# A change to a kernel

A Trainium2 kernel in raw Bass. Each change is traced through the code before it is run; then its result is given, and at the end why.

## The inputs

The reference program's inputs, by name, type and shape:

~~~text
x: float32 [4, 256, 256]
ctx_2048: float32 [4, 256, 256]
mask_Bx1xS2_ff0: float32 [4, 1, 256]
mask_BxSxS2_ff0: float32 [4, 256, 256]
L0_attn_Wq: float32 [256, 3072]
L0_attn_Wkv_a: float32 [256, 128]
L0_attn_kv_norm_w: float32 [64]
L0_attn_Wkv_b: float32 [64, 4096]
L0_attn_Wo: float32 [2048, 256]
L0_ffn_W: float32 [256, 256]
L0_ffn_gate_w: float32 [8, 256]
L0_ffn_A: float32 [8, 16, 256]
L0_ffn_B: float32 [8, 256, 16]
L1_attn_Wq: float32 [256, 2048]
L1_attn_Wk: float32 [256, 128]
L1_attn_Wv: float32 [256, 128]
L1_attn_Wo: float32 [2048, 256]
L1_xattn_Wq: float32 [256, 256]
L1_xattn_bq: float32 [256]
L1_xattn_Wkv: float32 [256, 512]
L1_xattn_bkv: float32 [512]
L1_xattn_Wp: float32 [256, 256]
L1_xattn_bp: float32 [256]
L1_ffn_lut: float32 [16]
L1_ffn_gate_idx: int32 [688, 256]
L1_ffn_up_idx: int32 [688, 256]
L1_ffn_down_idx: int32 [256, 688]
L2_attn_pre_norm_w: float32 [256]
L2_attn_w_a: float32 [256, 256]
L2_attn_w_i: float32 [256, 256]
L2_attn_w_v: float32 [256, 256]
L2_attn_out_proj_w: float32 [256, 256]
L2_attn_decay_bias: float32 [256]
L2_attn_ffn_norm_w: float32 [256]
L2_attn_w_gate_up: float32 [256, 2048]
L2_attn_w_down: float32 [1024, 256]
L2_xattn_w: float32 [256]
L2_xattn_u: float32 [256]
L2_ffn_gate_w: float32 [1024, 256]
L2_ffn_gate_b: float32 [1024]
L2_ffn_val_w: float32 [1024, 256]
L2_ffn_val_b: float32 [1024]
L2_ffn_out_w: float32 [256, 1024]
L2_ffn_out_b: float32 [256]
L3_attn_w_qkv: float32 [256, 768]
L3_attn_b_qkv: float32 [768]
L3_attn_w_out: float32 [256, 256]
L3_attn_b_out: float32 [256]
L3_xattn_wq: float32 [256, 256]
L3_xattn_bq: float32 [256]
L3_xattn_wk: float32 [256, 256]
L3_xattn_bk: float32 [256]
L3_xattn_wv: float32 [256, 256]
L3_xattn_bv: float32 [256]
L3_xattn_wo: float32 [256, 256]
L3_xattn_bo: float32 [256]
L3_ffn_W1: float32 [7, 256, 256]
L3_ffn_Wg: float32 [7, 256, 256]
L3_ffn_W2: float32 [7, 256, 256]
L3_ffn_Ws1: float32 [256, 256]
L3_ffn_Wsg: float32 [256, 256]
L3_ffn_Ws2: float32 [256, 256]
L3_ffn_gate_w: float32 [256, 7]
L3_ffn_gate_b: float32 [7]
L3_ffn_biases: float32 [7]
~~~

## The kernel

This version passes the check below. Parts that the changes do not touch are left out, as marked.

~~~python
import math
import numpy as np
import concourse.bass as bass
from concourse import mybir
from concourse.alu_op_type import AluOpType as ALU
ACT = mybir.ActivationFunctionType
AX = mybir.AxisListType
F32 = mybir.dt.float32
BF16 = mybir.dt.bfloat16
F16 = mybir.dt.float16
I16 = mybir.dt.int16
I32 = mybir.dt.int32
U32 = mybir.dt.uint32
P = 128
NB, S, D = 4, 256, 256
TB = S // P
# ... lines 17 to 19 left out
H = 16
# ... lines 21 to 28 left out
HD = D // H
# ... lines 30 to 37 left out
HG, GROUPS = 4, H // 4
UNITS = GROUPS * NB * 2
# ... lines 40 to 43 left out
    def up(self, *key):
        self.n += self.step
        if key:
            self.at[key] = self.n
        return self.sem, self.step
# ... lines 49 to 52 left out
def emit(programs, meet):
    asked = {p: next(p) for p in programs}
    while asked:
        moved = False
        for p in list(asked):
            while p in asked and asked[p] is not MEET and tuple(asked[p][1:]) in asked[p][0].at:
# ... lines 59 to 64 left out
        if asked and all(x is MEET for x in asked.values()):
# ... lines 66 to 72 left out
        if not moved:
            raise RuntimeError(str([(p.__name__, x if x is MEET else (x[0].sem.name, x[1:])) for p, x in asked.items()]))
# ... lines 75 to 88 left out
    def take(self, cols, dt=F32):
        words = cols if dt in (F32, I32, U32) else -(-cols // 2)
        r = self.region[:, self.at:self.at + words]
        self.at += words
        assert self.at <= self.region.shape[1], (self.at, self.region.shape)
        return r if dt == F32 else r.bitcast(dt)
# ... lines 95 to 98 left out
def build(nc, d, out):
# ... lines 100 to 106 left out
    banks = [Bank(x[:, c * 512:(c + 1) * 512]) for x in pair for c in range(2)] + [Bank(x) for x in rest_]
# ... lines 108 to 136 left out
    def views(n):
        ar = Cut(arena_a if n in (0, 3, 6, 9, 11) else arena_b)
        if n == 0:
            W["wkva"], W["knw"], W["rope_c"], W["rope_s"] = ar.take(KH * 128), ar.take(LORA), ar.take(TB * HR), ar.take(TB * HR)
            W["wq0"], W["wfo"], W["tri"], W["otb0"] = ar.take(KH * H * 128), ar.take(8 * D), ar.take(P, BF16), ar.take(1024)
            tmp = Cut(arena_b)
            W["wkb"], W["wqn"], W["wvb"], W["wo0"] = tmp.take(H * LORA), tmp.take(H * D), tmp.take(H * LORA), tmp.take(H * D)
# ... lines 144 to 163 left out
        if n == 9:
            W["wqkv9"], W["bqkv9"], W["wo9"], W["bo9"] = ar.take(KH * 3 * D), ar.take(3 * D), ar.take(GROUPS * D), ar.take(D)
# ... lines 166 to 182 left out
    def load(n):
        up = loaded[n].up if n in loaded else None
        if n == 0:
# ... lines 186 to 189 left out
            sp.dma_start(W["wq0"].rearrange("p (g k c) -> p g k c", g=GROUPS, k=KH)[:, :, :, 256:512],
                         d["L0_wrope"].rearrange("p (g k c) -> p g k c", g=GROUPS, k=KH)).then_inc(*up())
# ... lines 192 to 248 left out
    ts, vs, as_, gs = signal("tensor_steps"), signal("vector_steps"), signal("scalar_steps"), signal("gpsimd_steps")
# ... lines 250 to 256 left out
    def rsqrt(dst, src, tmp):
        v.wait_ge(*vs.now())
        v.tensor_scalar(dst.bitcast(I32), src.bitcast(I32), -0.5, float(0x5F3759DF), ALU.mult, ALU.add).then_inc(*vs.up())
        for _ in range(3):
            v.wait_ge(*vs.now())
            v.scalar_tensor_tensor(tmp, dst, -0.5, dst, ALU.mult, ALU.mult).then_inc(*vs.up())
            v.wait_ge(*vs.now())
            v.tensor_tensor(tmp, tmp, src, ALU.mult).then_inc(*vs.up())
            v.wait_ge(*vs.now())
            v.scalar_tensor_tensor(dst, tmp, 1.5, dst, ALU.add, ALU.mult).then_inc(*vs.up())
# ... lines 267 to 285 left out
    def norm_scalar(s, nf, bank_of=None):
        nm = tiny[:, 0:8]
        a.wait_ge(*(yield vs, s, "scale"))
        for b in range(NB):
            i = 2 * b + 1
            a.activation(nf[:, i * D:(i + 1) * D], x[:, i * D:(i + 1) * D], ACT.Identity,
                         scale=rs[:, i:i + 1], bias=nm[:, i:i + 1]).then_inc(*normed_a.up(s, b))
            if bank_of and b % 2:
                a.wait_ge(*(yield turned, s, b))
                a.copy(*copied_t(b, banks[bank_of(b)].f)).then_inc(*xt_a.up(s, b))
# ... lines 296 to 319 left out
        for _ in range(n):
# ... lines 321 to 352 left out
    def some(steps, n):
        for _ in range(n):
            answer = None
            while True:
# ... lines 357 to 360 left out
                if asks is None:
# ... lines 362 to 364 left out
    q_in_psum, q_t_v, q_t_a = signal("q_turned"), signal("q_t_by_vector"), signal("q_t_by_scalar")
    scored, neg_max, exped = signal("scores"), signal("negated_maxima"), signal("exponentials")
    p_in_psum, p_t_v, p_t_a = signal("probabilities_turned"), signal("probabilities_t_by_vector"), signal("probabilities_t_by_scalar")
    mixed, normed_o = signal("values_mixed"), signal("heads_normed")
    o_in_psum, o_t_v, o_t_a = signal("heads_turned"), signal("heads_t_by_vector"), signal("heads_t_by_scalar")
    out_made, out_added = signal("output_products"), signal("outputs_added")
    SCORE_BANKS = [banks[2], banks[3], banks[7]]
    class Attention:
        def __init__(self, s, dt, dv, scale, causal, outs=None, q_cols=0, depth=2):
# ... lines 374 to 379 left out
            self.oc = [w.take(TB * HG * dv) for _ in range(2)] if outs is None else outs
# ... lines 381 to 393 left out
    def mix_tensor(A, n, v_of):
        _, b, p, m = unit(n)
# ... lines 396 to 403 left out
        ins.then_inc(*mixed.up(A.s, n))
    def mix_vector(A, n, o4):
        _, b, p, m = unit(n)
# ... lines 407 to 412 left out
        v.wait_ge(*(yield mixed, A.s, n))
# ... lines 414 to 425 left out
    def probability_turns_vector(A, n):
        c = len(A.blocks) * P
        v.wait_ge(*(yield p_in_psum, A.s, n, 0))
        if n >= 2:
            v.wait_ge(*(yield mixed, A.s, n - 2))
        v.tensor_copy(A.pt[2 * n % 4][:, 0:c], banks[4].f[:, 0:c]).then_inc(*p_t_v.up(A.s, n))
    def probability_turns_scalar(A, n):
        c = len(A.blocks) * P
        a.wait_ge(*(yield p_in_psum, A.s, n, 1))
        if n >= 2:
            a.wait_ge(*(yield mixed, A.s, n - 2))
        a.copy(A.pt[(2 * n + 1) % 4][:, 0:c], banks[5].f[:, 0:c]).then_inc(*p_t_a.up(A.s, n))
# ... lines 438 to 455 left out
    def exponentials_scalar(A, n, src_of=score_bank):
        k = n % 2
        for hh in range(2):
# ... lines 459 to 464 left out
            for i in range(TB):
                c = slice(A.ko[i], A.ko[i] + A.kw[i])
                ins = a.activation(e[:, c], src[:, c], ACT.Exp, bias=A.mx[k][:, 2 * hh + i:2 * hh + i + 1], scale=A.scale,
# ... lines 468 to 470 left out
    def sums_vector(A, n):
        v.wait_ge(*(yield exped, A.s, n, 1))
        if n >= 2:
            v.wait_ge(*(yield shared, A.s, n - 2, 1))
        v.reciprocal(A.rl[n % 2], A.ls[n % 2]).then_inc(*vs.up(A.s, "sums", n))
# ... lines 476 to 491 left out
    def heads_tensor(A, n, moves):
        t.wait_ge(*(yield p_t_v, A.s, n))
        t.wait_ge(*(yield p_t_a, A.s, n))
        if n:
            t.wait_ge(*(yield o_t_v, A.s, n - 1))
        for out_, lhs_t, rhs, first, last in moves:
            ins = t.matmul(out_, lhs_t, rhs, start=first, stop=last)
        ins.then_inc(*mixed.up(A.s, n))
    def heads_vector(A, n, dst, src):
        v.wait_ge(*(yield mixed, A.s, n))
        if n >= 4:
            v.wait_ge(*(yield out_made, A.s, n // 2 - 2))
        v.tensor_copy(dst, src).then_inc(*o_t_v.up(A.s, n))
    def heads_product_tensor(A, m, blocks, weight):
# ... lines 506 to 508 left out
        t.wait_ge(*(yield o_t_v, A.s, 2 * m + 1))
        for i in range(TB):
            ins = products(t, y.f[:, i * D:(i + 1) * D], [(o[:, i * P:(i + 1) * P], weight(m // 4, j)) for j, o in enumerate(blocks)])
        ins.then_inc(*out_made.up(A.s, m))
    def heads_product_vector(A, m):
        b = m % 4
        v.wait_ge(*(yield out_made, A.s, m))
# ... lines 516 to 518 left out
    def l0_attention():
# ... lines 520 to 523 left out
        qb = [c2.take(TB * HG * P) for _ in range(2)]
# ... lines 525 to 530 left out
        wq = W["wq0"].rearrange("p (g k c) -> p g k c", g=GROUPS, k=KH)
        A = Attention(s, F32, LORA, (NOPE + ROPE) ** -0.5, True, outs=(), q_cols=512, depth=3)
        ot = [[W["otb0"][:, (2 * i + p) * S:(2 * i + p + 1) * S] for p in range(2)] for i in range(2)]
# ... lines 534 to 541 left out
        def tensor():
# ... lines 543 to 557 left out
            for gg in range(GROUPS):
# ... lines 559 to 562 left out
                for i in range(HG):
                    h = gg * HG + i
# ... lines 565 to 572 left out
                for i in range(HG):
                    h, hh = gg * HG + i, i % 2
# ... lines 575 to 578 left out
            for n in range(UNITS + 8):
# ... lines 580 to 589 left out
                if 0 <= n - 2 < UNITS:
# ... lines 591 to 597 left out
                    turns(t, id_f, [(bank.f[:, (hh * TB + i) * P:(hh * TB + i + 1) * P],
                                     qb[b % 2][:, i * 512 + (2 * p + hh) * P:i * 512 + (2 * p + hh + 1) * P])
                                    for hh in range(2) for i in range(TB)]).then_inc(*q_in_psum.up(s, u))
# ... lines 601 to 614 left out
                if 0 <= n - 8 and n % 2 == 0:
                    m = (n - 8) // 2
                    yield from heads_product_tensor(A, m, ot[m % 2], lambda g_, j: W["wfo"][:, g_ * 512 + j * D:g_ * 512 + (j + 1) * D])
            yield MEET
            yield MEET
        def vector():
# ... lines 621 to 643 left out
            for n in range(UNITS + 8):
                if 0 <= n - 4 < UNITS:
                    yield from sums_vector(A, n - 4)
                if 0 <= n - 6 < UNITS:
                    u = n - 6
                    yield from heads_vector(A, u, ot[u // 2 % 2][u % 2], banks[6].f[:, 0:S])
                if n < UNITS and n % 2 == 0:
                    _, b, _, m = unit(n)
                    q = qb[b % 2].rearrange("p (t h c) -> p t h c", t=TB, h=HG)
                    for i in range(TB):
# ... lines 654 to 657 left out
                        cos, sin = rc[:, i:i + 1, :].broadcast_to([P, HG, HR]), rsn[:, i:i + 1, :].broadcast_to([P, HG, HR])
# ... lines 659 to 664 left out
                if 0 <= n - 2 < UNITS and n % 2:
                    u = n - 2
                    v.wait_ge(*(yield q_in_psum, s, u))
# ... lines 668 to 670 left out
                if 0 <= n - 5 < UNITS:
                    yield from probability_turns_vector(A, n - 5)
# ... lines 673 to 682 left out
        def scalar():
# ... lines 684 to 690 left out
            for b in range(NB):
                a.wait_ge(*(yield ts, s, "kt", b))
                a.copy(kt_[:, b * S:(b + 1) * S], banks[6 + b % 2].f[:, 0:S]).then_inc(*as_.up(s, "kt", b))
            for gg in range(GROUPS):
                a.wait_ge(*(yield ts, s, "wq", gg))
                a.copy(wq[:, gg, :, 0:256], banks[gg % 2].f.rearrange("p (k c) -> p k c", k=KH)).then_inc(*as_.up(s, "wq", gg))
                a.wait_ge(*(yield ts, s, "wo", gg))
                a.copy(W["wfo"][:, gg * 512:(gg + 1) * 512], banks[2 + gg % 2].f).then_inc(*as_.up(s, "wo", gg))
            yield MEET
            for n in range(UNITS + 8):
                if n < UNITS and n % 2 == 0:
                    _, b, _, m = unit(n)
                    q = qb[b % 2].rearrange("p (t h c) -> p t h c", t=TB, h=HG)
                    for i in range(TB):
                        a.wait_ge(*(yield q_made, s, m, i))
                        if m >= 2 and i == 0:
                            a.wait_ge(*(yield q_in_psum, s, 2 * (m - 2) + 1))
                        a.copy(q[:, i, :, 0:LORA], A.bank01["q", m, i].f[:, 0:256].rearrange("p (h c) -> p h c", c=LORA)).then_inc(*q_lora.up(s, m, i))
                if 0 <= n - 2 < UNITS and n % 2 == 0:
                    u = n - 2
                    a.wait_ge(*(yield q_in_psum, s, u))
                    if u >= 2:
                        a.wait_ge(*(yield scored, s, u - 2, 1))
                    a.copy(A.qt[u % 2], A.bank01["qt", u].f).then_inc(*q_t_a.up(s, u))
                if 0 <= n - 5 < UNITS:
                    yield from probability_turns_scalar(A, n - 5)
# ... lines 717 to 720 left out
        def gpsimd():
# ... lines 722 to 735 left out
            for n in range(UNITS + 8):
                if n < UNITS and n % 2 == 0:
                    _, b, _, m = unit(n)
                    q = qb[b % 2].rearrange("p (t h c) -> p t h c", t=TB, h=HG)
# ... lines 740 to 782 left out
    def l0_cross():
# ... lines 784 to 799 left out
        def vector():
# ... lines 801 to 810 left out
            v.wait_ge(*(yield gs, s, "bias"))
# ... lines 812 to 817 left out
        def scalar():
            yield from norm_scalar(s, nf)
            for b in range(NB):
                a.wait_ge(*(yield turned, s, b))
                a.copy(xqt.rearrange("p (k c) -> p k c", k=KH)[:, :, b * S:(b + 1) * S],
                       banks[b].h[:, 0:KH * S].rearrange("p (k c) -> p k c", k=KH)).then_inc(*xt_a.up(s, b))
            yield MEET
        def gpsimd():
# ... lines 826 to 830 left out
            g.tensor_tensor(x3, x3, W["bias1"].rearrange("p (b o c) -> p b o c", b=NB, o=1).broadcast_to([P, NB, TB, D]),
                            ALU.add).then_inc(*gs.up(s, "bias"))
# ... lines 833 to 847 left out
    def gates_vector(G_, s):
# ... lines 849 to 865 left out
        if G_.biases is not None:
# ... lines 867 to 896 left out
    def l0_ffn():
# ... lines 898 to 954 left out
        def scalar():
            yield from norm_scalar(s, nf, low)
            yield from gates_scalar(G_, s)
            for b in range(NB):
# ... lines 959 to 961 left out
                a.copy(hwt[b % 2], banks[b % 2].f[:, 0:TB * P]).then_inc(*as_.up(s, "hwt", b))
# ... lines 963 to 969 left out
    def l1_attention():
# ... lines 971 to 974 left out
        qb = [c2.take(TB * HG * HD1) for _ in range(2)]
        A = Attention(s, F32, HD1, HD1 ** -0.5, False, outs=(), depth=3)
        ot = [[big_a[:, (4 * i + h) * S:(4 * i + h + 1) * S] for h in range(HG)] for i in range(2)]
# ... lines 978 to 984 left out
        def tensor():
# ... lines 986 to 999 left out
            for n in range(UNITS + 6):
                if 0 <= n - 4 < UNITS:
                    yield from heads_tensor(A, n - 4, head_moves(n - 4))
                if n < UNITS and n % 2 == 0:
                    gg, b, _, m = unit(n)
                    for hp in range(HG // 2):
# ... lines 1006 to 1027 left out
                if 0 <= n - 6 and n % 2 == 0:
                    m = (n - 6) // 2
                    yield from heads_product_tensor(A, m, ot[m % 2], lambda g_, j: W["wo3"][:, g_ * 1024 + j * D:g_ * 1024 + (j + 1) * D])
            yield MEET
            yield MEET
        def vector():
# ... lines 1034 to 1039 left out
            for n in range(UNITS + 6):
                if 0 <= n - 2 < UNITS:
                    yield from sums_vector(A, n - 2)
# ... lines 1043 to 1045 left out
                if 0 <= n - 3 < UNITS:
                    yield from probability_turns_vector(A, n - 3)
# ... lines 1048 to 1057 left out
        def scalar():
            yield from norm_scalar(s, nf, low)
            for b in range(NB):
                a.wait_ge(*(yield ts, s, "k", b))
                a.copy(kt[:, b * S:(b + 1) * S], banks[6 + b % 2].f[:, 0:S]).then_inc(*as_.up(s, "k", b))
            yield MEET
            for n in range(UNITS + 6):
                if n < UNITS and n % 2 == 0:
                    _, b, _, m = unit(n)
                    for hp in range(HG // 2):
# ... lines 1068 to 1070 left out
                        a.copy(qb[b % 2][:, hp * 512:(hp + 1) * 512], A.bank01["q", m, hp].f).then_inc(*q_lora.up(s, m, hp))
                if 0 <= n - 3 < UNITS:
                    yield from probability_turns_scalar(A, n - 3)
# ... lines 1074 to 1097 left out
    def l1_cross():
# ... lines 1099 to 1122 left out
        def heads(r):
            return r.rearrange("p (h c) -> p h c", c=HD)
        def each(r):
            return bcast(r.rearrange("p (h o) -> p h o", o=1), HD)
# ... lines 1127 to 1132 left out
        def tensor():
# ... lines 1134 to 1169 left out
            for n in range(N + 7):
# ... lines 1171 to 1180 left out
                if 0 <= n - 7 < N:
# ... lines 1182 to 1186 left out
                    products(t, banks[6 + h % 2].f[:, i * HD:(i + 1) * HD],
                             [(pt[u % 6][:, j * P:(j + 1) * P], vi[:, h * HD + j * D:h * HD + j * D + HD]) for j in range(NT)]).then_inc(*mixed.up(s, u))
# ... lines 1189 to 1192 left out
        def vector():
            yield from norm_vector(s, nf, high)
            v.wait_ge(*(yield loaded[4], "all"))
            for b in range(NB):
                for which in range(2):
                    dst, bank, bias = ((kv if which else qv)[b % 2], banks[2 * which + b % 2], W["bk4" if which else "bq4"])
# ... lines 1199 to 1201 left out
                    v.tensor_tensor(dst.rearrange("p (t c) -> p t c", t=TB), bank.f.rearrange("p (t c) -> p t c", t=TB),
                                    bias.rearrange("p (o c) -> p o c", o=1).broadcast_to([P, TB, D]), ALU.add).then_inc(*vs.up(s, "kv" if which else "q", b))
                    s1 = sc[2 + b % 2][:, 32:64] if which else sq[:, b * 32:(b + 1) * 32]
                    r1 = sc[which * 2 + b % 2][:, 0:32]
                    f = 1.0 if which else HD ** -0.5
# ... lines 1207 to 1246 left out
            for n in range(N + 8):
# ... lines 1248 to 1254 left out
                if 0 <= n - 7 < N and at(n - 7)[1] == NT - 1:
# ... lines 1256 to 1263 left out
                    v.wait_ge(*(yield mixed, s, n - 7))
                    v.tensor_tensor(oc.rearrange("p (i f) -> p i f", i=NT)[:, :, h * HD:(h + 1) * HD],
                                    banks[6 + h % 2].f[:, 0:NT * HD].rearrange("p (i f) -> p i f", i=NT), each(r_), ALU.mult).then_inc(*normed_o.up(s, h))
# ... lines 1267 to 1271 left out
        def scalar():
            yield from norm_scalar(s, nf, high)
            a.wait_ge(*(yield loaded[4], "all"))
            for k in range(KH):
                for c in range(2):
                    a.wait_ge(*(yield ts, s, "v", k, c))
                    a.activation(vtf[:, k * 1024 + c * 512:k * 1024 + (c + 1) * 512], banks[2 * k + c].f, ACT.Identity,
                                 bias=W["bv4"][:, k:k + 1]).then_inc(*as_.up(s, "v", k, c))
            a.wait_ge(*(yield gs, s, "zeros"))
            for b in range(NB):
                for n in range(3):
# ... lines 1283 to 1286 left out
                    for i in range(TB):
                        a.copy(slots4(kx, b * TB + i)[:, :, :, n, :], pairs(kt_[b % 2] if n else kv[b % 2], i)).then_inc(*as_.up())
# ... lines 1289 to 1291 left out
            a.copy(svb, banks[4].f[:, 0:D]).then_inc(*as_.up(s, "svb"))
            for k in range(KH):
                for c in range(2):
                    z = 2 * k + c
                    a.wait_ge(*(yield ts, s, "vi", z))
                    a.copy(vi.rearrange("p (i f) -> p i f", i=NT)[:, c * 4:c * 4 + 4, k * P:(k + 1) * P],
                           banks[4 + (k + c) % 2].h[:, 0:512].rearrange("p (i f) -> p i f", i=4)).then_inc(*as_.up(s, "vi", z))
            yield MEET
            for n in range(N):
# ... lines 1301 to 1305 left out
                a.activation(eb[n % 4], wide[n % 3], ACT.Exp, bias=mx[:, z:z + 1], scale=sq[:, h + i * 16:h + i * 16 + 1],
# ... lines 1307 to 1311 left out
        def gpsimd():
# ... lines 1313 to 1317 left out
            for b in range(NB):
                g.wait_ge(*(yield vs, s, "clipped", 0, b))
                for i in range(TB):
                    g.tensor_scalar(slots4(qx, b * TB + i), pairs(qv[b % 2], i).rearrange("p r e (o c) -> p r e o c", o=1).broadcast_to([P, H // 2, 2, 4, HD]),
# ... lines 1322 to 1344 left out
        def sync():
            yield MEET
            turn_pair(0)
            for n in range(N):
# ... lines 1349 to 1354 left out
                if n >= 6:
                    sp.wait_ge(*(yield mixed, s, n - 6))
# ... lines 1357 to 1363 left out
    def output_of_all_tensor(O):
        for b in range(NB + 1):
            if b:
# ... lines 1367 to 1369 left out
                for i in range(TB):
                    t.wait_ge(*(yield (o_t_a if i else o_t_v), O.s, c))
                    ins = products(t, banks[2 + c % 2].f[:, i * D:(i + 1) * D],
                                   [(O.bufs[(2 * c + i) % 4][:, j * P:(j + 1) * P], O.weight(j)) for j in range(KH)])
                ins.then_inc(*out_made.up(O.s, c))
            if b < NB:
                o = O.outs[:, b * CB:(b + 1) * CB]
                if O.scale is not None:
                    t.wait_ge(*(yield vs, O.s, "scaled", b))
                for i in range(TB):
                    if b:
                        t.wait_ge(*(yield (o_t_a if i else o_t_v), O.s, b - 1))
                    turns(t, id_f, [(banks[i].f[:, j * P:(j + 1) * P], o[:, i * D + j * P:i * D + (j + 1) * P]) for j in range(KH)]).then_inc(*o_in_psum.up(O.s, b, i))
    def output_of_all_vector(O):
        for b in range(NB + 1):
            if b:
                v.wait_ge(*(yield out_made, O.s, b - 1))
                finish(O.s, b - 1, banks[2 + (b - 1) % 2].f)
            if b < NB:
                if O.scale is not None:
# ... lines 1390 to 1392 left out
                if b >= 2:
                    v.wait_ge(*(yield out_made, O.s, b - 2))
                v.tensor_copy(O.bufs[2 * b % 4][:, 0:D], banks[0].f[:, 0:D]).then_inc(*o_t_v.up(O.s, b))
    def output_of_all_scalar(O):
        for b in range(NB):
            a.wait_ge(*(yield o_in_psum, O.s, b, 1))
            if b >= 2:
                a.wait_ge(*(yield out_made, O.s, b - 2))
            a.copy(O.bufs[(2 * b + 1) % 4][:, 0:D], banks[1].f[:, 0:D]).then_inc(*o_t_a.up(O.s, b))
# ... lines 1402 to 1469 left out
    def gated_scalar(F):
        for n in range(NT + 1):
# ... lines 1472 to 1477 left out
            if 0 <= n - 1 < NT:
# ... lines 1479 to 1482 left out
                for dst, src in hidden_turned(F, i, 1):
                    ins = a.copy(dst, src)
# ... lines 1485 to 1511 left out
    def l2_attention():
# ... lines 1513 to 1529 left out
        def scaled_turn_scalar(part, b):
            a.wait_ge(*(yield turned, s, part, b))
            a.copy(*copied_t(b, banks[6 + b % 2].f)).then_inc(*xt_a.up(s, part, b))
# ... lines 1533 to 1568 left out
        def vector():
            v.wait_ge(*(yield loaded[6], "all"))
            v.tensor_scalar(ndb, W["db6"], -1.0, None, ALU.mult).then_inc(*vs.up(s, "bias"))
# ... lines 1572 to 1640 left out
        def scalar():
# ... lines 1642 to 1644 left out
            a.wait_ge(*(yield vs, s, "bias"))
            for b in range(NB):
                z = buf[b][0]
                a.wait_ge(*(yield ts, s, "aiv", b, 0))
                for k2 in range(KH):
                    ins = a.activation(z[:, k2 * S:(k2 + 1) * S], banks[b % 2].f[:, k2 * S:(k2 + 1) * S], ACT.Exp, scale=-1.0, bias=ndb[:, k2:k2 + 1])
# ... lines 1651 to 1653 left out
            for b in range(NB):
# ... lines 1655 to 1657 left out
                a.activation(z, z, ACT.Ln, bias=1.0).then_inc(*as_.up(s, "ln", b))
# ... lines 1659 to 1704 left out
    def l2_cross():
# ... lines 1706 to 1786 left out
        def scalar():
            yield from norm_scalar(s, nf, low)
            for n in range(NB + 1):
# ... lines 1790 to 1797 left out
                if n < NB:
# ... lines 1799 to 1807 left out
                    for k in range(KH):
                        a.activation(seg(e1)[:, k], seg(e1)[:, k], ACT.Exp, bias=W["wu7"][:, KH + k:KH + k + 1]).then_inc(*as_.up(s, "e1", b, k))
# ... lines 1810 to 1844 left out
    def quantise(dst, src, inv, tmp, hi=127.0):
        v.tensor_scalar(tmp, src, inv, MAGIC, ALU.mult, ALU.add).then_inc(*vs.up())
        v.wait_ge(*vs.now())
        return v.tensor_scalar(dst, tmp, MAGIC, hi, ALU.subtract, ALU.min)
# ... lines 1849 to 1866 left out
    def integers_scalar(s, dst_t):
        for b in range(NB):
            a.wait_ge(*(yield turned, s, b))
            a.copy(dst_t.rearrange("p (k c) -> p k c", k=KH)[:, :, b * S:(b + 1) * S],
                   banks[b % 2].h[:, 0:KH * S].rearrange("p (k c) -> p k c", k=KH)).then_inc(*xt_a.up(s, b))
    def ternary_vector(s, n, dst, src, cols, gm, tmp):
# ... lines 1873 to 1878 left out
        v.tensor_scalar(tmp, src, gm[:, 1:2], MAGIC, ALU.mult, ALU.add).then_inc(*vs.up())
        v.wait_ge(*vs.now())
        v.tensor_scalar(tmp, tmp, MAGIC, 1.0, ALU.subtract, ALU.min).then_inc(*vs.up())
        v.wait_ge(*vs.now())
        v.tensor_scalar(dst, tmp, -1.0, None, ALU.max).then_inc(*vs.up(s, "weights", n))
    rounded_ = signal("hidden_rounded")
    def l2_ffn():
# ... lines 1886 to 1976 left out
                    v.tensor_scalar(do_[:, i:i + 1], do_[:, i:i + 1], 1e-5, 1.0 / 127.0, ALU.max, ALU.mult).then_inc(*vs.up())
                    v.wait_ge(*vs.now())
                    v.reciprocal(io[:, i:i + 1], do_[:, i:i + 1]).then_inc(*vs.up(s, "inverse", i))
                    v.wait_ge(*vs.now())
                    v.tensor_scalar(do_[:, i:i + 1], do_[:, i:i + 1], gam[:, 4:5], None, ALU.mult).then_inc(*vs.up())
                if 0 <= n - 2 < NT:
                    i = n - 2
                    v.wait_ge(*(yield rounded_, s, i))
                    if i >= 3:
                        v.wait_ge(*(yield h_in_psum, s, i - 3, 1))
                    v.tensor_scalar(hq[i % 3], rnd[i % 2], MAGIC, 127.0, ALU.subtract, ALU.min).then_inc(*vs.up(s, "hidden", i))
                if 0 <= n - 4 < NT and (n - 4) % TB == TB - 1:
                    b = (n - 4) // TB
                    y = banks[6 + b % 2]
                    v.wait_ge(*(yield gs, s, "x"))
                    v.wait_ge(*(yield down_made, s, n - 4))
                    v.wait_ge(*vs.now())
                    for i in range(b * TB, (b + 1) * TB):
                        xs = x[:, i * D:(i + 1) * D]
                        v.scalar_tensor_tensor(xs, y.f[:, i % TB * D:(i % TB + 1) * D], do_[:, i:i + 1], xs, ALU.mult, ALU.add).then_inc(*added.up(s, b, i % TB))
                    v.wait_ge(*added.now())
                    statistics(b)
            yield MEET
        def scalar():
            yield from norm_scalar(s, nf)
            yield from integers_scalar(s, xqt)
            for n in range(NT + 3):
                if n < NT:
                    a.wait_ge(*(yield hid_up, s, n, 0, 1))
                    a.activation(ga[n % 3], ga[n % 3], ACT.Silu).then_inc(*silued.up(s, n))
                if 0 <= n - 3 < NT:
                    i = n - 3
                    a.wait_ge(*(yield h_in_psum, s, i, 1))
                    if i >= 2:
                        a.wait_ge(*(yield down_made, s, i - 2))
                    a.copy(tw[(2 * i + 1) % 4], banks[5].h[:, 0:512]).then_inc(*h_t_a.up(s, i))
            yield MEET
        def gpsimd():
            g.wait_ge(*(yield normed_v, s, NB - 1))
            g.wait_ge(*(yield normed_a, s, NB - 1))
            g.wait_ge(*(yield loaded[8], "all"))
            g.tensor_tensor(x8, x8, rows8(W["bo8"]), ALU.add).then_inc(*gs.up(s, "x"))
            for n in range(NT + 1):
                if n < NT:
                    g.wait_ge(*(yield silued, s, n))
                    g.wait_ge(*(yield hid_up, s, n, 1, 1))
                    g.tensor_tensor(ga[n % 3], ga[n % 3], va[n % 2], ALU.mult).then_inc(*gated_.up(s, n))
                if n:
                    i = n - 1
                    g.wait_ge(*gated_.now())
                    g.wait_ge(*(yield vs, s, "inverse", i))
                    if i >= 2:
                        g.wait_ge(*(yield vs, s, "hidden", i - 2))
                    g.tensor_scalar(rnd[i % 2], ga[i % 3], io[:, i:i + 1], MAGIC, ALU.mult, ALU.add).then_inc(*rounded_.up(s, i))
            yield MEET
        def sync():
            load(9)
            yield MEET
        return tensor, vector, scalar, gpsimd, sync
    Q_SLOTS = ((0, 3), (3, 6), (6, 8))
    K_SLOTS = ((0, 3, 6), (1, 4, 7), (2, 5))
    part_a, part_v, rest_of = signal("query_parts"), signal("key_parts"), signal("part_rests")
    masked = signal("scores_masked")
    class Narrow:
        def __init__(self, A, s_, qx, kx, tmp, outs):
            self.A, self.s_, self.qx, self.kx, self.tmp = A, s_, qx, kx, tmp
            self.outs = outs.rearrange("p (b t c) -> p b t c", b=NB, t=TB)
        def place(self, n):
# ... lines 2045 to 2051 stand in the diff
        return r.rearrange("p t (h c) -> p t h c", h=HG)
    def slots(r):
        return r.rearrange("p (t h s c) -> p t h s c", t=TB, h=HG, s=8)
    def parts_vector(N, m, n):
        cur, k5 = N.current(m, n), slots(N.kx[m % 2])
        if n:
            v.wait_ge(*(yield rest_of, N.A.s, m, n - 1))
        ks = K_SLOTS[n]
        for i in range(TB):
            src = cur[:, i, 64:128].rearrange("p (h o c) -> p h o c", h=HG, o=1)
            ins = v.tensor_copy(k5[:, i, :, ks[0]:ks[-1] + 1:3, :], src.broadcast_to([P, HG, len(ks), HD]))
        ins.then_inc(*part_v.up(N.A.s, m, n))
    def parts_scalar(N, m, n):
        cur, q5 = N.current(m, n), slots(N.qx[m % 2])
        if n:
            a.wait_ge(*(yield rest_of, N.A.s, m, n - 1))
        lo, hi = Q_SLOTS[n]
        for i in range(TB):
            src = cur[:, i, 0:64].rearrange("p (h o c) -> p h o c", h=HG, o=1)
            ins = a.copy(q5[:, i, :, lo:hi, :], src.broadcast_to([P, HG, hi - lo, HD]))
        ins.then_inc(*part_a.up(N.A.s, m, n))
    def parts_gpsimd(N, m, n):
        cur, t3 = N.current(m, n), N.current(m, 1)
        q5, k5 = slots(N.qx[m % 2]), slots(N.kx[m % 2])
        g.wait_ge(*(yield part_a, N.A.s, m, n))
        g.tensor_tensor(by_head(t3[:, :, 0:64]), by_head(cur[:, :, 0:64]), q5[:, :, :, Q_SLOTS[n][0], :], ALU.subtract)
        g.wait_ge(*(yield part_v, N.A.s, m, n))
        g.tensor_tensor(by_head(t3[:, :, 64:128]), by_head(cur[:, :, 64:128]), k5[:, :, :, K_SLOTS[n][0], :], ALU.subtract).then_inc(*rest_of.up(N.A.s, m, n))
    def narrow_turns_tensor(N, u):
        A = N.A
        _, b, p, m = unit(u)
        bank, empty = A.next_bank(("qt", u), (q_t_v if u % 2 else q_t_a, A.s, u))
        t.wait_ge(*(yield part_a, A.s, m, 2))
        t.wait_ge(*(yield part_v, A.s, m, 2))
        if empty:
            t.wait_ge(*(yield empty))
        turns(t, id_b, [(bank.h[:, z * 512 + (hh * TB + i) * P:z * 512 + (hh * TB + i + 1) * P],
                         x_[m % 2][:, (i * HG + 2 * p + hh) * P:(i * HG + 2 * p + hh + 1) * P])
                        for z, x_ in enumerate((N.qx, N.kx)) for hh in range(2) for i in range(TB)]).then_inc(*q_in_psum.up(A.s, u))
    def narrow_turned(N, u):
        return N.A.qt[u % 2], N.A.bank01["qt", u].h
    def narrow_scores_tensor(N, u, empties, mask_tile=None):
        A = N.A
        qt = A.qt[u % 2]
        t.wait_ge(*(yield (q_t_v if u % 2 else q_t_a), A.s, u))
        for hh in range(2):
            if free := score_bank_free(A, u, hh, empties):
                t.wait_ge(*(yield free))
            for i in range(TB):
                o = score_bank(u, hh)[:, i * S:(i + 1) * S]
                lq, kk = qt[:, (hh * TB + i) * P:(hh * TB + i + 1) * P], qt[:, 512 + hh * S:512 + (hh + 1) * S]
                if mask_tile is not None and i == 0:
                    t.matmul(o[:, 0:P], lq, kk[:, 0:P], start=True, stop=True)
                    ins = t.matmul(o[:, P:], *mask_tile, start=True, stop=True)
                else:
                    ins = t.matmul(o, lq, kk, start=True, stop=True)
            ins.then_inc(*scored.up(A.s, u, hh))
    def narrow_tensor(N, project, empties, mask_tile=None):
        for n in range(UNITS + 6):
            if 0 <= n - 3 < UNITS:
                yield from narrow_turns_tensor(N, n - 3)
            if 0 <= n - 4 < UNITS:
                yield from narrow_scores_tensor(N, n - 4, empties, mask_tile)
            if n < UNITS and n % 2 == 0:
                yield from project(n // 2)
            if 0 <= n - 6 < UNITS:
                yield from mix_tensor(N.A, n - 6, N.value)
            if 0 <= n - 5 < UNITS:
                yield from probability_turns_tensor(N.A, n - 5)
    def narrow_vector(N, project, maxima):
        A = N.A
        for n in range(UNITS + 6):
            if 0 <= n - 3 < UNITS and n % 2 == 0:
                u = n - 3
                v.wait_ge(*(yield q_in_psum, A.s, u))
                if u >= 2:
                    v.wait_ge(*(yield scored, A.s, u - 2, 1))
                v.tensor_copy(*narrow_turned(N, u)).then_inc(*q_t_v.up(A.s, u))
            if 0 <= n - 4 < UNITS:
                yield from maxima(n - 4)
            if 0 <= n - 1 < UNITS and n % 2 == 0:
                yield from parts_vector(N, n // 2 - 1, 2)
            if n < UNITS and n % 2 == 0:
                yield from project(n // 2)
                yield from parts_vector(N, n // 2, 0)
            if n < UNITS and n % 2:
                yield from parts_vector(N, n // 2, 1)
            if 0 <= n - 6 < UNITS:
                yield from mix_vector(A, n - 6, N.place(n - 6))
            if 0 <= n - 5 < UNITS:
                yield from probability_turns_vector(A, n - 5)
    def narrow_scalar(N, projected, src_of):
        A = N.A
        for n in range(UNITS + 6):
            if 0 <= n - 3 < UNITS and n % 2:
                u = n - 3
                a.wait_ge(*(yield q_in_psum, A.s, u))
                if u >= 2:
                    a.wait_ge(*(yield scored, A.s, u - 2, 1))
                a.copy(*narrow_turned(N, u)).then_inc(*q_t_a.up(A.s, u))
            if 0 <= n - 1 < UNITS and n % 2 == 0:
                yield from parts_scalar(N, n // 2 - 1, 2)
            if n < UNITS and n % 2 == 0:
                a.wait_ge(*(yield projected, A.s, "qkv", n // 2))
                yield from parts_scalar(N, n // 2, 0)
            if n < UNITS and n % 2:
                yield from parts_scalar(N, n // 2, 1)
            if 0 <= n - 5 < UNITS:
                yield from probability_turns_scalar(A, n - 5)
            if 0 <= n - 4 < UNITS:
                yield from exponentials_scalar(A, n - 4, src_of)
    def qkv_free(A, m):
        if m >= 2:
            v.wait_ge(*(yield q_in_psum, A.s, 2 * (m - 2) + 1))
        if m >= 4:
            v.wait_ge(*(yield mixed, A.s, 2 * (m - 4) + 1))
    def l3_attention():
        s = "l3a"
        nf = big_a[:, 0:NB * CB]
# ... lines 2171 to 2180 stand in the diff
        MASKED = -10000.0 * HD ** 0.5
# ... lines 2182 to 2188 stand in the diff
            return m // GROUPS, m % GROUPS
        def qkv_tensor(m):
            b, gg = batch_and_group(m)
            bank, empty = A.next_bank(("q", m), (vs, s, "values", m))
            if empty:
                t.wait_ge(*(yield empty))
            for i in range(TB):
                ins = products(t, bank.f[:, i * 192:(i + 1) * 192],
                               [(lhs(xt, b * TB + i, k), W["wqkv9"][:, gg * 384 + k * 192:gg * 384 + (k + 1) * 192]) for k in range(KH)])
            ins.then_inc(*q_made.up(s, m))
# ... lines 2199 to 2237 stand in the diff
            ins.then_inc(*out_made.up(s, b))
        def out_vector(b):
# ... lines 2240 to 2246 stand in the diff
                m, bank = A.mx[u % 2][:, 2 * hh:2 * hh + 2], score_bank(u, hh)
                v.wait_ge(*(yield scored, s, u, hh))
                if u >= 2:
                    v.wait_ge(*(yield exped, s, u - 2, 1))
                v.copy_predicated(bank.rearrange("p (t k) -> p t k", k=P)[:, 0:4:3, :], of_tiles(later_i), of_tiles(neg)).then_inc(*vs.up())
                v.wait_ge(*vs.now())
                v.tensor_reduce(m, bank.rearrange("p (t k) -> p t k", t=TB), AX.X, ALU.max).then_inc(*vs.up())
                v.wait_ge(*vs.now())
                v.tensor_scalar(m, m, -A.scale, None, ALU.mult).then_inc(*neg_max.up(s, u, hh))
        def tensor():
            yield from norm_tensor(s, nf, low)
# ... lines 2258 to 2275 stand in the diff
            v.tensor_copy(later_i, later).then_inc(*vs.up())
            yield from norm_vector(s, nf, low)
# ... lines 2278 to 2295 stand in the diff
                    yield from qkv_vector(n // 2)
                    v.wait_ge(*vs.now())
# ... lines 2298 to 2305 stand in the diff
        def scalar():
# ... lines 2307 to 2312 stand in the diff
                    if u >= 2:
                        a.wait_ge(*(yield scored, s, u - 2, 1))
                    a.copy(*narrow_turned(N, u)).then_inc(*q_t_a.up(s, u))
                if 0 <= n - 1 < UNITS and n % 2 == 0:
                    yield from parts_scalar(N, n // 2 - 1, 2)
                if n < UNITS and n % 2 == 0:
                    a.wait_ge(*(yield vs, s, "qkv", n // 2))
# ... lines 2320 to 2327 stand in the diff
        def gpsimd():
            l3 = of_tiles(later)
            g.memset(neg, MASKED).then_inc(*gs.up())
            g.memset(later, 0.0).then_inc(*gs.up())
            g.wait_ge(*gs.now())
            g.affine_select(out=l3, in_=l3, pattern=[[0, TB], [-1, P]], compare_op=ALU.is_ge,
                            fill=1.0, base=0, channel_multiplier=1).then_inc(*gs.up(s, "later"))
            g.memset(fill_l, 100.0 / P).then_inc(*gs.up())
            g.memset(fill_r, MASKED / 100.0).then_inc(*gs.up())
            for r in vs_:
                g.memset(r, 0.0).then_inc(*gs.up())
            g.wait_ge(*(yield normed_v, s, NB - 1))
            g.wait_ge(*(yield normed_a, s, NB - 1))
            g.wait_ge(*(yield loaded[9], "all"))
            g.tensor_tensor(x8, x8, rows8(W["bo9"]), ALU.add).then_inc(*gs.up())
            yield MEET
            for n in range(LAST):
                if 0 <= n - 5 < UNITS:
                    yield from shares_gpsimd(A, n - 5)
                if n < UNITS:
                    yield from parts_gpsimd(N, n // 2, n % 2)
            yield MEET
        def sync():
            load(10)
            yield from meetings(2)
        return tensor, vector, scalar, gpsimd, sync
    def l3_cross():
        s, so = "l3x", "l3x_out"
        nf = big_a[:, 0:NB * CB]
        xq = big_b[:, 0:1024].bitcast(BF16)
        xqt = xt.bitcast(BF16)[:, 0:NB * CB]
        c = Cut(big_a, NB * CB)
        qx, kx = [c.take(1024, BF16) for _ in range(2)], [c.take(1024, BF16) for _ in range(2)]
        c = Cut(big_b, 1024)
        s_ = [c.take(TB * 192) for _ in range(NB)]
        tmp = [c.take(TB * 128) for _ in range(2)]
        dg, tq = c.take(D), c.take(D)
        outs = nf
        dq, iv = tiny[:, 48:56], tiny[:, 56:64]
        wqt, swb = [W["wq10t"], W["wo10t"]], [W["sw10a"], W["sw10b"]]
        b4 = W["b10"][:, 0:4 * 192].rearrange("p (g c) -> p g c", g=4)[:, :, 0:64]
        bo = W["b10"][:, 4 * 192:]
        A = Attention(s, BF16, HD, 1.0, False, outs=(), q_cols=1024)
        N = Narrow(A, s_, qx, kx, tmp, outs)
        SCALE = (1.0 / 127.0, 1e-8, ALU.mult, ALU.max)
        def of_tiles(r):
            return r.rearrange("p (t c) -> p t c", t=TB)
        def bias(gg, lo, hi):
            return W["b10"][:, gg * 192 + lo:gg * 192 + hi].rearrange("p (o c) -> p o c", o=1).broadcast_to([P, TB, hi - lo])
        def project_tensor(m):
            gg, b = m // 4, m % 4
            bank, empty = A.next_bank(("q", m), (vs, s, "keys", m))
            if empty:
                t.wait_ge(*(yield empty))
            for i in range(TB):
                products(t, bank.f[:, i * 192:i * 192 + 64],
                         [(lhs(xqt, b * TB + i, k), wqt[0][:, gg * 64 + k * D:gg * 64 + k * D + 64]) for k in range(KH)])
                ins = products(t, bank.f[:, i * 192 + 64:(i + 1) * 192],
                               [(lhs(ctx_t, b * TB + i, k), W["wkv10"][:, gg * 256 + k * 128:gg * 256 + (k + 1) * 128]) for k in range(KH)])
            ins.then_inc(*q_made.up(s, m))
        def project_vector(m):
            gg, b = m // 4, m % 4
            v.wait_ge(*(yield q_made, s, m))
            s3, p3 = of_tiles(s_[b]), of_tiles(A.bank01["q", m].f[:, 0:384])
            yield from qkv_free(A, m)
            for i in range(TB):
                v.scalar_tensor_tensor(s3[:, i, 0:64], p3[:, i, 0:64], dq[:, b * TB + i:b * TB + i + 1],
                                       swb[0][:, gg * 64:gg * 64 + 64], ALU.mult, ALU.mult).then_inc(*vs.up(s, "queries", m, i))
            v.tensor_tensor(s3[:, :, 64:192], p3[:, :, 64:192], bias(gg, 64, 192), ALU.add).then_inc(*vs.up(s, "keys", m))
# ... lines 2397 to 2430 left out
        def vector():
# ... lines 2432 to 2449 left out
            v.tensor_scalar(b4, b4, HD ** -0.5, None, ALU.mult).then_inc(*vs.up())
# ... lines 2451 to 2470 left out
        def scalar():
            for n in range(2):
                a.wait_ge(*(yield ts, s, "scales", n))
                a.activation(swb[n], banks[2 + n].f[:, 0:D], ACT.Copy, scale=1.0 if n else HD ** -0.5).then_inc(*as_.up())
                a.wait_ge(*(yield ts, s, "weights", n))
                a.copy(wqt[n], banks[4 + n].h[:, 0:512]).then_inc(*as_.up())
# ... lines 2477 to 2484 left out
        def gpsimd():
            yield MEET
            for n in range(UNITS):
                m = n // 2
                if n % 2 == 0:
                    s3 = of_tiles(s_[m % 4])
                    g.wait_ge(*(yield vs, s, "queries", m, TB - 1))
                    g.tensor_tensor(s3[:, :, 0:64], s3[:, :, 0:64], bias(m // 4, 0, 64), ALU.add).then_inc(*gs.up(s, "qkv", m))
# ... lines 2493 to 2495 left out
            for b in range(NB):
                x3 = of_tiles(x_of(b))
# ... lines 2498 to 2503 left out
    def l3_ffn():
# ... lines 2505 to 2577 left out
        def scalar():
# ... lines 2579 to 2581 left out
            for n in range(EU + 2):
# ... lines 2583 to 2588 left out
                if 0 <= n - 2 < EU and n % 2:
# ... lines 2590 to 2593 left out
                    a.copy(ht[u % 4], banks[5].f).then_inc(*h_t_a.up(s, u))
# ... lines 2595 to 2658 left out
def layouts(i):
# ... lines 2660 to 2714 left out
    wo = i["L3_attn_w_out"].reshape(4, 4, HD, D)
# ... lines 2716 to 2718 left out
    r["L3x_b"] = np.concatenate([qkv_by_group(np.concatenate([i[f"L3_xattn_b{c}"] for c in "qkv"]), 3), i["L3_xattn_bo"]])
# ... lines 2720 to 2741 left out
~~~

## The check

Each version is built for the chip and then run in the instruction-level simulator with its race detector on. The run must end, and the outputs must be finite and agree with the reference within bounds. A version can fail by a data race, a semaphore race, a deadlock, NaN or inf, wrong values, a read of memory that it has not written, or a refusal by the build. The simulator fills memory that was never written with NaN and refuses most reads of bytes that still belong to an earlier tile. The race detector takes semaphore waits and drains, with what follows from them, as order. Queue order serves between TensorE's matmuls and transposes, except in the row-tile case below; on another engine it does not order a compute instruction's write after an earlier compute instruction's read, whatever the distance. It also counts as data races, when nothing orders them, two engines on one PSUM bank and 32-partition quadrant, reads included; two matmuls from different row tiles of one tiling mode into one bank and quadrant; and two Pool instructions in which different Q7 cores both read or both write the same 16 partitions, the cores being counted from each operand's start partition. A wait on an engine's compute instruction covers its earlier compute instructions. Most reads of SBUF or PSUM bytes last written under another tensor's name are refused, padding included.

## Change 1, to the kernel above

~~~diff
--- before.py
+++ after.py
@@ -2045,7 +2045,7 @@
             gg, b, p, _ = unit(n)
             return self.outs[:, b, :, gg * 64 + p * 32:gg * 64 + p * 32 + 32].rearrange("p t (h c) -> p h t c", h=2)
         def current(self, m, n):
-            return (self.tmp[m % 2] if n else self.s_[m % 4]).rearrange("p (t c) -> p t c", t=TB)
+            return (self.tmp[m % 2] if n else self.s_[m % len(self.s_)]).rearrange("p (t c) -> p t c", t=TB)
         def value(self, b, i, j):
             return self.s_[b][:, j * 192 + 128 + i * HD:j * 192 + 128 + (i + 1) * HD]
     def by_head(r):
@@ -2171,10 +2171,10 @@
         c = Cut(big_a, NB * CB)
         qx, kx = [c.take(1024, BF16) for _ in range(2)], [c.take(1024, BF16) for _ in range(2)]
         c = Cut(big_b)
-        s_ = [c.take(TB * 128) for _ in range(4)]
+        s_ = [c.take(TB * 128) for _ in range(2)]
         tmp = [c.take(TB * 128) for _ in range(2)]
         HS = 32
-        vs_ = [c.take(TB * HG * HS) for _ in range(4)]
+        vs_ = [c.take(TB * HG * HS) for _ in range(6)]
         c = Cut(arena_a, 4096)
         neg, later, later_i = c.take(2 * P), c.take(2 * P), c.take(2 * P, I32)
         fill_l, fill_r = c.take(P, BF16), c.take(P, BF16)
@@ -2182,7 +2182,7 @@
         A = Attention(s, BF16, HD, HD ** -0.5, False, outs=(), q_cols=1024, depth=3)
         N = Narrow(A, s_, qx, kx, tmp, nf)
         ot = [big_a[:, i * GROUPS * S:(i + 1) * GROUPS * S] for i in range(2)]
-        LAST = UNITS + 9
+        LAST = UNITS + 10
         def of_tiles(r):
             return r.rearrange("p (t c) -> p t c", t=TB)
         def batch_and_group(m):
@@ -2199,39 +2199,42 @@
         def qkv_vector(m):
             b, gg = batch_and_group(m)
             v.wait_ge(*(yield q_made, s, m))
-            yield from qkv_free(A, m)
+            if m >= 2:
+                v.wait_ge(*(yield q_in_psum, s, 2 * (m - 2) + 1))
+            if m >= 6:
+                v.wait_ge(*(yield mixed, s, 2 * (m - 6) + 1))
             bias = W["bqkv9"][:, gg * 192:(gg + 1) * 192].rearrange("p (o c) -> p o c", o=1).broadcast_to([P, TB, 192])
             made = of_tiles(A.bank01["q", m].f[:, 0:384])
-            v.tensor_tensor(of_tiles(s_[m % 4]), made[:, :, 0:128], bias[:, :, 0:128], ALU.add).then_inc(*vs.up(s, "qkv", m))
-            v.tensor_tensor(vs_[m % 4].rearrange("p (t h c) -> p t h c", t=TB, h=HG)[:, :, :, 0:HD],
+            v.tensor_tensor(of_tiles(s_[m % 2]), made[:, :, 0:128], bias[:, :, 0:128], ALU.add).then_inc(*vs.up(s, "qkv", m))
+            v.tensor_tensor(vs_[m % 6].rearrange("p (t h c) -> p t h c", t=TB, h=HG)[:, :, :, 0:HD],
                             by_head(made[:, :, 128:192]), by_head(bias[:, :, 128:192]), ALU.add).then_inc(*vs.up(s, "values", m))
         def head_moves(n):
             m = n // 2
             for j in range(TB):
                 for hh in range(2):
                     h = 2 * (n % 2) + hh
-                    yield (banks[6].f[h * HS:(h + 1) * HS, 0:S], vs_[m % 4][:, (j * HG + h) * HS:(j * HG + h + 1) * HS],
+                    yield (banks[6].f[h * HS:(h + 1) * HS, 0:S], vs_[m % 6][:, (j * HG + h) * HS:(j * HG + h + 1) * HS],
                            A.pt[(2 * n + hh) % 4][:, j * S:(j + 1) * S], j == 0, j == TB - 1)
         def heads_tensor_of_pair(n):
             m = n // 2
             t.wait_ge(*(yield p_t_v, s, n))
             t.wait_ge(*(yield p_t_a, s, n))
             if n % 2 == 0 and m:
-                t.wait_ge(*(yield o_t_v, s, m - 1))
+                t.wait_ge(*(yield o_t_a, s, m - 1))
             for out_, lhs_t, rhs, first, last in head_moves(n):
                 ins = t.matmul(out_, lhs_t, rhs, start=first, stop=last)
             ins.then_inc(*mixed.up(s, n))
         def heads_copied(m):
             b, gg = batch_and_group(m)
-            v.wait_ge(*(yield mixed, s, 2 * m + 1))
+            a.wait_ge(*(yield mixed, s, 2 * m + 1))
             if gg == 0 and b >= 2:
-                v.wait_ge(*(yield out_made, s, b - 2))
-            v.tensor_copy(ot[b % 2][:, gg * S:(gg + 1) * S], banks[6].f[:, 0:S]).then_inc(*o_t_v.up(s, m))
+                a.wait_ge(*(yield out_made, s, b - 2))
+            a.copy(ot[b % 2][:, gg * S:(gg + 1) * S], banks[6].f[:, 0:S]).then_inc(*o_t_a.up(s, m))
         def out_tensor(b):
             y, empty = A.next_bank(("y", b), (added, s, b))
             if empty:
                 t.wait_ge(*(yield empty))
-            t.wait_ge(*(yield o_t_v, s, GROUPS * b + GROUPS - 1))
+            t.wait_ge(*(yield o_t_a, s, GROUPS * b + GROUPS - 1))
             for i in range(TB):
                 ins = products(t, y.f[:, i * D:(i + 1) * D], [(ot[b % 2][:, gg * S + i * P:gg * S + (i + 1) * P], W["wo9"][:, gg * D:(gg + 1) * D])
                                                               for gg in range(GROUPS)])
@@ -2240,7 +2243,7 @@
             v.wait_ge(*(yield out_made, s, b))
             finish(s, b, A.bank01["y", b].f)
         def batch_at(n):
-            u = n - 9
+            u = n - 10
             return u // 8 if u >= 0 and u % 8 == 7 else None
         def masked_maxima(u):
             for hh in range(2):
@@ -2258,18 +2261,18 @@
             yield MEET
             t.wait_ge(*(yield loaded[9], "all"))
             for n in range(LAST):
-                if 0 <= n - 7 < UNITS:
-                    yield from heads_tensor_of_pair(n - 7)
                 if 0 <= n - 3 < UNITS:
                     yield from narrow_turns_tensor(N, n - 3)
                 if 0 <= n - 4 < UNITS:
                     yield from narrow_scores_tensor(N, n - 4, exped, (fill_l, fill_r))
+                if 0 <= n - 8 < UNITS:
+                    yield from heads_tensor_of_pair(n - 8)
                 if n < UNITS and n % 2 == 0:
                     yield from qkv_tensor(n // 2)
+                if batch_at(n) is not None:
+                    yield from out_tensor(batch_at(n))
                 if 0 <= n - 6 < UNITS:
                     yield from share_turns_tensor(A, n - 6)
-                if batch_at(n) is not None:
-                    yield from out_tensor(batch_at(n))
             yield MEET
         def vector():
             v.wait_ge(*(yield gs, s, "later"))
@@ -2278,18 +2281,18 @@
             yield MEET
             v.wait_ge(*(yield loaded[9], "all"))
             for n in range(LAST):
-                if 0 <= n - 5 < UNITS:
-                    yield from sums_vector(A, n - 5)
+                if 0 <= n - 7 < UNITS:
+                    yield from probability_turns_vector(A, n - 7)
                 if 0 <= n - 3 < UNITS and n % 2 == 0:
                     u = n - 3
                     v.wait_ge(*(yield q_in_psum, s, u))
                     if u >= 2:
                         v.wait_ge(*(yield scored, s, u - 2, 1))
                     v.tensor_copy(*narrow_turned(N, u)).then_inc(*q_t_v.up(s, u))
-                if 0 <= n - 7 < UNITS and n % 2 == 0:
-                    yield from heads_copied((n - 7) // 2)
                 if 0 <= n - 4 < UNITS:
                     yield from masked_maxima(n - 4)
+                if 0 <= n - 5 < UNITS:
+                    yield from sums_vector(A, n - 5)
                 if 0 <= n - 1 < UNITS and n % 2 == 0:
                     yield from parts_vector(N, n // 2 - 1, 2)
                 if n < UNITS and n % 2 == 0:
@@ -2298,8 +2301,6 @@
                     yield from parts_vector(N, n // 2, 0)
                 if n < UNITS and n % 2:
                     yield from parts_vector(N, n // 2, 1)
-                if 0 <= n - 6 < UNITS:
-                    yield from probability_turns_vector(A, n - 6)
                 if batch_at(n) is not None:
                     yield from out_vector(batch_at(n))
             yield MEET
@@ -2307,6 +2308,10 @@
             yield from norm_scalar(s, nf, low)
             yield MEET
             for n in range(LAST):
+                if 0 <= n - 10 < UNITS and n % 2 == 0:
+                    yield from heads_copied((n - 10) // 2)
+                if 0 <= n - 7 < UNITS:
+                    yield from probability_turns_scalar(A, n - 7)
                 if 0 <= n - 3 < UNITS and n % 2:
                     u = n - 3
                     a.wait_ge(*(yield q_in_psum, s, u))
@@ -2320,8 +2325,6 @@
                     yield from parts_scalar(N, n // 2, 0)
                 if n < UNITS and n % 2:
                     yield from parts_scalar(N, n // 2, 1)
-                if 0 <= n - 6 < UNITS:
-                    yield from probability_turns_scalar(A, n - 6)
                 if 0 <= n - 4 < UNITS:
                     yield from exponentials_scalar(A, n - 4)
             yield MEET
~~~

### Trace

**Step 1. The hunks in order.**
- H1, `current`: `s_[m % 4]` becomes `s_[m % len(self.s_)]`.
- H2: `s_` goes from 4 buffers to 2 and `vs_` from 4 to 6, in `big_b`.
- H3: `LAST` = 42 (`UNITS` = 32).
- H4, `qkv_vector`: waits on `q_in_psum 2(m-2)+1` and `mixed 2(m-6)+1`; writes `s_[m % 2]` and `vs_[m % 6]`.
- H5: `head_moves` reads `vs_[m % 6]`; the bank 6 wait and `out_tensor` use `o_t_a`; `heads_copied` moves to ScalarE (bank 6 to `ot`).
- H6: `batch_at` uses `n - 10`.
- H7, tensor: heads at `n - 8`, after the scores; `out_tensor` before the share turns.
- H8, vector: probability copies at `n - 7`, first in the step; sums after the maxima; `heads_copied` removed.
- H9, scalar: `heads_copied((n - 10) // 2)` on even n, then probability copies at `n - 7`.

**Step 2. Space and H1.** `s_`, `tmp` and `vs_` each take 256 words. Before: 4 + 2 + 4 = 10 buffers. After: 2 + 2 + 6 = 10 buffers, so the total stays at 2560 words. `for r in vs_: g.memset(r, 0.0)` covers all six. In `l3_cross`, `s_` has `NB` = 4 entries, so the index there is unchanged.

**Step 3. Is `s_[m % 2]` overwritten while still read?** The readers of `s_` for m−2 are part 0 of `parts_vector`, `parts_scalar` and `parts_gpsimd`. The writer waits on `q_in_psum 2(m-2)+1`. That turn waited on `part_a (m-2, 2)` and `part_v (m-2, 2)`, each of which waited on `rest_of (m-2, 1)`. That increment covers the earlier Pool reads and the earlier part copies. For m=2 the vector step is 4, and `q_in_psum 1` is issued at tensor step 4. Closed.

**Step 4. `vs_[m % 6]`.** For m=6 the write to `vs_[0]` waits on `mixed 1`, the last read of m=0. Tensor issues it at step 9, and the vector write is at step 12. For m=15, slot 3 waits on `mixed 19` (m=9). The read by the heads follows `p_t_v n`, which is a later vector instruction than the `values` write, so the write is covered.

**Step 5. Bank 6 and `ot`.** Heads n=2m run at tensor step 2m+8 and wait on `o_t_a m-1`, issued first in scalar step 2(m−1)+10 = 2m+8. That copy waits on `mixed 2m-1`, from tensor step 2m+7. No cycle results. Odd n writes partitions 64 to 127 and follows the even one in the TensorE queue; the copy of m waits for both. A ScalarE read of PSUM into SBUF is legal. Coverage: scalar steps 10, 12, …, 40 give m = 0…15.

`out_tensor(b)` runs at step 8b+17 (17, 25, 33, 41, and 41 < 42) and waits on `o_t_a 4b+3`, from scalar step 8b+16. The overwrite of `ot[b % 2]` (m=4b, step 8b+10) waits on `out_made b-2`, from step 8b+1. `ot` lies over `nf`, whose readers end before the first `MEET`. All of these close.

**Step 6. `pt` and banks 4 and 5.** The copies for u = n−7 wait on `p_in_psum u` (tensor step n−1) and `mixed u-2` (tensor step n−1). Heads u, at step u+8, read `pt` written at step u+7. The slots `(2u + hh) % 4` repeat every two units, which matches `mixed n - 2`. The wait by which `share_turns_tensor` finds banks 4 and 5 empty is left out. Its likely partner, `p_t u-1`, is the first thing issued in the same vector step (bank 4) and in the same scalar step has at most `heads_copied` ahead of it (bank 5), so the order of steps permits it.

**Step 7. Sums after the maxima.** `sums_vector(n-5)` waits on `exped n-5` (scalar step n−1) and `shared n-7` (Pool step n−2). Pool step n begins with `shares_gpsimd(n-5)`, whose body is left out. The vector lines ahead of the sums wait on tensor steps up to n, and those need `part_v (m, 2)` from vector step 2m+2, which is earlier. `parts_vector` waits on `rest_of` from Pool step n−1. No cycle appears.

**Step 8. Waits that left the vector queue.** The removed block held `mixed 2m+1` and `out_made b-2`. The latter is still observed in `out_vector`, and the former is needed only for `vs_` and `pt`, which have their own waits. `out_vector` keeps its `out_made` wait.

**Step 9. The order of `next_bank` allocations.** `A.next_bank` registers a signal that frees the bank and returns the signal of an earlier holder. Its body is left out; the name `bank01` indicates two banks used in turn. The tensor order per step is `qt (n-3)`, `q` on even n, and `y` at steps 8b+17. These steps are odd: u = n−10 = 7 gives n=17, while the old code gave n=16.

With two banks in turn, each allocation waits on the release of the one two places back. Sequence: step 16 has qt13 and q8, step 17 has qt14 and y0, step 18 has qt15 and q9, and step 19 has qt16.
- qt14 waits for the qt13 copy (vector step 16).
- y0 waits on `values 8` (vector step 16).
- qt15 waits for the qt14 copy (scalar step 17).
- q9 waits on `added b=0` (end of vector step 17).
- qt16 waits for the qt15 copy (vector step 18).

Every release comes from an earlier step, and `out_vector(0)` needs only `out_made 0` from tensor step 17.

**Step 10. A cycle inside one step?** At tensor step 18 the scores of u=14 need `q_t_a 14` (step 17) and a free score bank through `exped`, from an earlier unit; `score_bank_free` is left out. The latest exponentials before this point are for u=13, at scalar step 17. Heads 10 need `o_t_a 4`, first in scalar step 18, which needs `mixed 9` only. Later in scalar step 18, `qkv 9` needs `q_made 9`, issued after heads 10. At vector step 18 the maxima need `scored 14`, issued before the heads. At odd step 17, the scalar qt14 copy comes after the probability copy of u=10, which needs the end of tensor step 16. That end needs `shared 10` from Pool step 15. The links named run backwards in steps, or in order inside one step.

**Step 11. The tail.** The share turns end at step 37, the probability copies at 38 and the heads at 39. The copy of m=15 is at 40, and `out_tensor(3)` and `out_vector(3)` are at 41. Every signal waited on is produced.

**Step 12. Forecast.** No fault follows from the printed lines. The riskiest new access is the overwrite of `s_[m % 2]`, closed by `v.wait_ge(*(yield q_in_psum, s, 2 * (m - 2) + 1))` through the `rest_of` chain. The next is the ScalarE read of bank 6, closed by the `mixed` and `o_t_a` waits. The remaining risk lies in the bodies left out: `next_bank`, `share_turns_tensor`, `shares_gpsimd` and `finish`. The version is expected to pass.

Verdict before the run: it passes the check (chance of passing: 80 in 100).

### Result

The version passed the check. It also gave the right result on a Trainium2 chip.

## Why change 1 passed

A near version failed with a data race:

~~~text
PsumBankConflict: PSUM bank conflict (core 0): PE WRITE(bank6) and the earlier Activation READ(bank6) both use PSUM bank 6, partitions 0-31, and nothing orders them: the earlier instruction is Activation instruction #869 and engine PE is only synchronized with Activation instructions through #865.
Prior Instruction I-14468 : ACT TensorCopy wait:S[values_mixed]>=194 out=[dt.float32@big_a_set:[[4096, 128], [1, 256]]] in=[dt.float32@bank6_set:[[512, 128], [1, 256]]]  update:S[heads_t_by_scalar]++1
[cut]
~~~

From that version to this one (the hunks that bear on the fault; 2 others are left out):

~~~diff
--- before.py
+++ after.py
@@ -2209,6 +2209,4 @@
             v.tensor_tensor(vs_[m % 6].rearrange("p (t h c) -> p t h c", t=TB, h=HG)[:, :, :, 0:HD],
                             by_head(made[:, :, 128:192]), by_head(bias[:, :, 128:192]), ALU.add).then_inc(*vs.up(s, "values", m))
-        def heads_of(m):
-            return banks[6].f[:, (m % 2) * S:(m % 2 + 1) * S]
         def head_moves(n):
             m = n // 2
@@ -2216,5 +2214,5 @@
                 for hh in range(2):
                     h = 2 * (n % 2) + hh
-                    yield (heads_of(m)[h * HS:(h + 1) * HS, :], vs_[m % 6][:, (j * HG + h) * HS:(j * HG + h + 1) * HS],
+                    yield (banks[6].f[h * HS:(h + 1) * HS, 0:S], vs_[m % 6][:, (j * HG + h) * HS:(j * HG + h + 1) * HS],
                            A.pt[(2 * n + hh) % 4][:, j * S:(j + 1) * S], j == 0, j == TB - 1)
         def heads_tensor_of_pair(n):
@@ -2222,6 +2220,6 @@
             t.wait_ge(*(yield p_t_v, s, n))
             t.wait_ge(*(yield p_t_a, s, n))
-            if n % 2 == 0 and m >= 2:
-                t.wait_ge(*(yield o_t_a, s, m - 2))
+            if n % 2 == 0 and m:
+                t.wait_ge(*(yield o_t_a, s, m - 1))
             for out_, lhs_t, rhs, first, last in head_moves(n):
                 ins = t.matmul(out_, lhs_t, rhs, start=first, stop=last)
@@ -2232,5 +2230,5 @@
             if gg == 0 and b >= 2:
                 a.wait_ge(*(yield out_made, s, b - 2))
-            a.copy(ot[b % 2][:, gg * S:(gg + 1) * S], heads_of(m)).then_inc(*o_t_a.up(s, m))
+            a.copy(ot[b % 2][:, gg * S:(gg + 1) * S], banks[6].f[:, 0:S]).then_inc(*o_t_a.up(s, m))
         def out_tensor(b):
             y, empty = A.next_bank(("y", b), (added, s, b))
~~~

The place most likely to break is bank 6, which TensorE writes in `head_moves` and ScalarE now reads in `heads_copied`. The rule comes from the check and from the Trainium skill, "PSUM — Partial Sum Buffer": two engines on one bank and 32-partition quadrant collide even on disjoint columns, so the guard goes by bank, not by address.

The passing version alternates strictly. The copy of m waits on `mixed, s, 2 * m + 1`. The first matmul of the next m waits at `t.wait_ge(*(yield o_t_a, s, m - 1))`, and the odd unit follows it in the TensorE queue.

The near version split bank 6 into column halves with `heads_of(m)` and waited only on `o_t_a, s, m - 2`. The copy of m−1 from one half was then unordered with the matmuls of m into the other half. The message shows this: a PE write and the ACT copy I-14468 (waiting on `values_mixed`, raising `heads_t_by_scalar`) on bank 6, partitions 0-31, with PE synchronized through #865 but not #869. The write is likely the first matmul of an even unit, since h = 0 covers partitions 0 to 31. No chip run of the near version is shown; the skill page reports status 1004 for such overlaps.

The trace in hindsight. Step 5 decided it: it tied heads 2m at tensor step 2m+8 to `o_t_a m-1` and the copy to `mixed 2m-1`, though it never stated the bank-and-quadrant rule.

Step 12 ranked `s_[m % 2]` above bank 6; the near version's race lay at bank 6. Steps 6, 7, 9 and 10 rested on left-out bodies (`share_turns_tensor`, `shares_gpsimd`, `next_bank`, `score_bank_free`, `finish`). Step 9 guessed two banks in turn from the name `bank01`, and step 5 took the readers of `nf` on trust. The pass settles that these bodies hold no deadlock or detected race under the new schedule.

To carry over. When a PSUM evacuation moves to another engine or another step, check that the next matmul into that bank and quadrant waits on the latest copy out of it. Two column halves of one bank are not a double buffer between TensorE and a reader.
